# A change to a kernel

A Trainium2 kernel in raw Bass. Each change is traced through the code before it is run; then its result is given, and at the end why.

## The inputs

The reference program's inputs, by name, type and shape:

~~~text
x: float32 [3125, 256]
src: int32 [50000]
dst: int32 [50000]
edge_weight: float32 [50000]
node_vec1: float32 [3125, 1]
node_vec1_n2: float32 [3125, 1]
L0_gnn_weight: float32 [256, 256]
L0_gnn_bias: float32 [256]
L1_gnn_W1: float32 [256, 256]
L1_gnn_att_src1: float32 [4, 64]
L1_gnn_att_dst1: float32 [4, 64]
L1_gnn_b1: float32 [256]
L1_gnn_W2: float32 [256, 256]
L1_gnn_att_src2: float32 [1, 256]
L1_gnn_att_dst2: float32 [1, 256]
L1_gnn_b2: float32 [256]
L2_gnn_W_self: float32 [256, 256]
L2_gnn_W_neigh: float32 [256, 256]
L3_gnn_W: float32 [256, 256]
L3_gnn_att_src: float32 [4, 64]
L3_gnn_att_dst: float32 [4, 64]
L3_gnn_bias: float32 [256]
~~~

## The kernel

This version passes the check below. Parts that the changes do not touch are left out, as marked.

~~~python
import numpy as np
import concourse.bass as bass
from concourse import mybir
from contextlib import ExitStack
fp32 = mybir.dt.float32
bf16 = mybir.dt.bfloat16
i32 = mybir.dt.int32
u8 = mybir.dt.uint8
ALU = mybir.AluOpType
ACT = mybir.ActivationFunctionType
X = mybir.AxisListType.X
P = 128
# ... lines 13 to 18 left out
        self.engine, self.sem, self.n = engine, sem, 0
# ... lines 20 to 22 left out
    def link(self, instruction):
        self.step(instruction)
        self.engine.wait_ge(self.sem, self.n)
def gnn_kernel(nc, a, out):
    N, F = a["x"].shape
# ... lines 28 to 33 left out
    U = 8
    C = -(-(E + 1) // (P * U)) * U
    Q = C // QB
    EP = C * P
    CX = C + NT - 1
    CX = -(-CX // U) * U
# ... lines 40 to 48 left out
    GROUP = 8
    RING = 7
    PIECE = GROUP * P
    PN = C // GROUP
    assert PN % RING == 0 and E % P and Q * QB == C and POS_N % PIECES == 0 and PW <= 512 and PAD >= N and C % U == 0
# ... lines 54 to 56 left out
    one_hots = nc.dram_tensor("one_hots", (2, PN, P, PIECE), bf16, kind="Internal").ap()
# ... lines 58 to 60 left out
    def sb(stack, name, shape, dt):
        names[0] += 1
        return stack.enter_context(nc.sbuf_tensor(f"{name}_{names[0]}", shape, dt))
    def banks(stack, name, n):
        names[0] += 1
        return [stack.enter_context(nc.psum_tensor(f"{name}_{names[0]}_{i}", [P, 512], fp32)) for i in range(n)]
    def sem(stack, name):
        names[0] += 1
        s = stack.enter_context(nc.semaphore(f"{name}_{names[0]}"))
        stack.callback(lambda: nc.sync.sem_clear(s))
        return s
    with top:
# ... lines 73 to 78 left out
        gidx_d = sb(top, "gidx_d", [P, CX], fp32)
        gidx_s = sb(top, "gidx_s", [P, CX], fp32)
        local_d = sb(top, "local_d", [P, CX], fp32)
        local_s = sb(top, "local_s", [P, CX], fp32)
        w_s = sb(top, "w_s", [P, CX], fp32)
        tile_d = sb(top, "tile_d", [1, CX], i32)
        tile_s = sb(top, "tile_s", [1, CX], i32)
        begin_d = sb(top, "begin_d", [1, NT], i32)
        hot_tile = sb(top, "hot_tile", [NT, CX], bf16)
# ... lines 88 to 129 left out
        with ExitStack() as ph:
# ... lines 131 to 160 left out
            with ExitStack() as st, nc.Block() as block:
                ps = banks(st, "load", 1)
# ... lines 163 to 171 left out
                def _(sp):
# ... lines 173 to 182 left out
                    for b in range(QB):
                        n = min(Q, full - b * Q)
                        src = a["dst"]
                        sp.dma_start(order[0:n, b, :], bass.AP(src.tensor, src.offset + b * Q * P, [[P, n], [1, P + 1]])).then_inc(loaded, 16)
# ... lines 187 to 203 left out
            with ExitStack() as st, nc.Block() as block:
# ... lines 205 to 243 left out
                def _(pool):
                    with pool.If(pool.value_load(unsorted[0:1, 0:1], min_val=0, max_val=1)):
# ... lines 246 to 248 left out
                        with pool.Fori(0, COLS) as j:
                            pool.tensor_copy(i_slot[:, :], rank_di[:, bass.ds(j, 1)]).then_inc(staged, 1)
                            pool.tensor_copy(r_slot[:, :].unsqueeze(1), rec[:, bass.ds(j, 1), :]).then_inc(staged, 1)
                            pool.wait_ge(staged, 2 * j + 2)
                            pool.nop(nofuse=True)
                            pool.indirect_dma_start(out=records, out_offset=bass.IndirectOffsetOnAxis(ap=i_slot[:, :], axis=0),
                                                    in_=r_slot[:, :], in_offset=None).then_inc(sort_done, 16)
                            pool.wait_ge(sort_done, 16 * j + 16)
                        pool.sem_inc(scattered, 1)
                @block.vector
                def _(dve):
                    with dve.If(dve.value_load(unsorted[0:1, 0:1], min_val=0, max_val=1)):
# ... lines 261 to 269 left out
                        for n in range(KN):
# ... lines 271 to 273 left out
                            with dve.Fori(0, COLS) as j:
                                v.n = base + 3 * j
                                key = rows_f[:, 1, bass.ds(j, 1)]
                                v.link(dve.tensor_scalar(same[:, :], keys[:, :], key, None, ALU.is_lt, ALU.add,
                                                         accum_out=below[:, 0, bass.ds(j, 1)]))
                                v.link(dve.tensor_scalar(same[:, :], keys[:, :], key, None, ALU.is_equal))
                                v.link(dve.scalar_tensor_tensor(same[:, :], place_in[:, :], own_in[:, bass.ds(j, 1)], same[:, :],
                                                                ALU.is_lt, ALU.mult, accum_out=below[:, 1, bass.ds(j, 1)]))
                            v.n = base + 3 * COLS
                            dve.sem_inc(keys_used, 1)
# ... lines 284 to 286 left out
                        dve.sem_inc(ranked, 1)
# ... lines 288 to 291 left out
            with ExitStack() as st, nc.Block() as block:
                ps = banks(st, "edges", 6)
# ... lines 294 to 310 left out
                def _(sp):
# ... lines 312 to 319 left out
                    with nc.allow_non_contiguous_dma(reason="one value per chunk"):
# ... lines 321 to 325 left out
                        for b in range(QB):
                            n = Q if b < QB - 1 else Q - 1
                            at = b * Q + 1
                            sp.dma_start(next_first[0:n, b:b + 1],
                                         dst_padded.rearrange("(c p) -> c p", p=P)[at:at + n, 0:1]).then_inc(looked, 16)
                @block.vector
                def _(dve):
# ... lines 333 to 362 left out
                    for w in range(2):
                        v.link(dve.tensor_reduce(counts[:, w, :], hot_hi[w][:, :, :], X, ALU.add))
                    dve.sem_inc(counted, 1)
# ... lines 366 to 387 left out
                    dve.sem_inc(picks_made, 1)
                    for col, empty in ((gidx_d, 0.0), (local_d, -1.0), (gidx_s, 0.0), (local_s, -1.0), (w_s, 0.0), (tile_d, 0), (tile_s, 0)):
                        v.step(dve.memset(col[:, C:CX], empty))
                    v.link(dve.memset(hot_tile[:, C:CX], 0.0))
                    v.step(dve.tensor_copy(tile_d[:, C:C + NT - 1], iota[0:1, 1:NT]))
                    v.step(dve.tensor_copy(tile_s[:, C:C + NT - 1], iota[0:1, 1:NT]))
                    v.step(dve.tensor_scalar(hot_tile[:, C:C + NT - 1], iota[0:NT, 1:NT], part[0:NT, 0:1], None, ALU.is_equal))
                    v.link(dve.tensor_copy(hi_rep[:, 1, :], ps[4][:, 0:C]))
                    v.step(dve.tensor_scalar(hot_tile[:, 0:C], hi_rep[0:NT, 1, :], part[0:NT, 0:1], None, ALU.is_equal))
# ... lines 397 to 410 left out
                    dve.sem_inc(last_made, 1)
# ... lines 412 to 424 left out
                def _(pe):
                    pe.wait_ge(cast, 2)
                    for n, rows in enumerate((rows_f[:, 0, :], rows_f[:, 1, :], rows_w[:, :])):
                        for b in range(QB):
                            last = nc.tensor.transpose(ps[n][:, b * Q:(b + 1) * Q], rows[:, b * P:(b + 1) * P], ident[0:Q, 0:Q])
                        last.then_inc(turned, 1)
# ... lines 431 to 434 left out
                    for k in range(2):
                        for b in range(QB):
                            last = nc.tensor.matmul(ps[5][:, k * NT:(k + 1) * NT], rows_f[:, k, b * P:(b + 1) * P], begin_pick[:, 1, b, :],
                                                    start=(b == 0), stop=(b == QB - 1))
                    last.then_inc(picked, 1)
                    pe.wait_ge(last_made, 1)
                    for b in range(QB):
                        last = nc.tensor.transpose(ps[0][:, b * Q:(b + 1) * Q], last_rows[:, b, :], ident[0:Q, 0:Q])
                    last.then_inc(turned, 1)
            with ExitStack() as st, nc.Block() as block:
                ps = banks(st, "place", 4)
                hot = sb(st, "hot", [P, NT, C], bf16)
                place = sb(st, "place", [P, NT, C], fp32)
                before = sb(st, "before", [P, P], bf16)
# ... lines 449 to 477 left out
                def _(pe):
                    pe.wait_ge(const_made, 3)
                    pe.wait_ge(hot_made, 1)
                    flat = hot[:, :, :].rearrange("p t c -> p (t c)")
# ... lines 482 to 488 left out
                def _(dve):
                    v = Chain(dve, sv)
                    dve.tensor_copy(hot[:, :, :], hot_hi[0][:, :, :]).then_inc(hot_made, 1)
                    flat = place[:, :, :].rearrange("p t c -> p (t c)")
                    for n in range(PIECES):
# ... lines 494 to 499 left out
                        dve.sem_inc(placed, 1)
                    v.link(dve.tensor_tensor(place[:, :, :], place[:, :, :], hot[:, :, :], ALU.mult))
                    v.link(dve.tensor_reduce(rank[:, :], place[:, :, :].rearrange("p t c -> p c t"), X, ALU.add))
                    v.link(dve.tensor_copy(rank_i[:, :], rank[:, :]))
            with ExitStack() as st, nc.Block() as block:
# ... lines 505 to 508 left out
                hot = sb(st, "hot", [P, RING, PIECE], bf16)
# ... lines 510 to 522 left out
                ps_t = banks(st, "turn", 2)
                ps_h = banks(st, "prod", 2)
# ... lines 525 to 529 left out
                product = sem(st, "product")
# ... lines 531 to 533 left out
                TURNS = 2 * PN // RING
                @block.vector
                def _(dve):
                    v = Chain(dve, sv)
                    norm_statistics(v, stats, mv, var, rstd, shift, var_made, dev, dev_made)
                    for t in range(NT + 3):
# ... lines 540 to 544 left out
                        if 1 <= t <= NT:
                            u = t - 1
                            dve.wait_ge(turned, u + 1)
                            if u >= 2:
                                dve.wait_ge(product, u - 1)
                            dve.tensor_scalar(f_t[:, u % 2, :], ps_t[u % 2][:, 0:F], 0.0, None, ALU.max).then_inc(f_ready, 1)
                        if t >= 3:
                            u = t - 3
                            dve.wait_ge(product, u + 1)
# ... lines 554 to 557 left out
                    def one_hot(r):
                        dve.tensor_scalar(hot[:, r, :], low[:, r, :], part[:, 0:1], None, ALU.is_equal).then_inc(hot_made, 1)
# ... lines 560 to 562 left out
                    with dve.Fori(1, TURNS) as i:
# ... lines 564 to 568 left out
                def _(pe):
                    def turn(t):
# ... lines 571 to 573 left out
                        for k in range(K2):
                            last = nc.tensor.transpose(ps_t[t % 2][:, k * P:(k + 1) * P], normed[:, t % 3, k * P:(k + 1) * P], ident[:, :])
                        last.then_inc(turned, 1)
                    turn(0)
                    for t in range(NT):
                        if t + 1 < NT:
                            turn(t + 1)
# ... lines 581 to 583 left out
                        for k in range(K2):
                            last = nc.tensor.matmul(ps_h[t % 2][:, 0:F], f_t[:, t % 2, k * P:(k + 1) * P], W_sb[:, k, 0:F],
                                                    start=(k == 0), stop=(k == K2 - 1))
                        last.then_inc(product, 1)
                @block.sync
                def _(sp):
                    low_pieces = low_rows.rearrange("w (n e) -> (w n) e", e=PIECE)
                    hot_pieces = one_hots.rearrange("w n p e -> (w n) p e")
                    def load(n, r):
                        sp.dma_start(low[:, r, :], row_broadcast(low_pieces[bass.ds(n, 1), :].rearrange("o e -> (o e)"))).then_inc(low_in[r], 16)
                    def store(n, r):
                        sp.wait_ge(hot_made, n + 1)
                        sp.dma_start(hot_pieces[bass.ds(n, 1), :, :].rearrange("o p e -> p (o e)"), hot[:, r, :]).then_inc(hot_out[r], 16)
                    for r in range(RING):
                        load(r, r)
# ... lines 599 to 602 left out
                    with sp.Fori(0, TURNS - 1) as i:
                        for r in range(RING):
                            store(RING * i + r, r)
                            load(RING * i + r + RING, r)
# ... lines 607 to 613 left out
                def _(act):
                    def stage(s, c):
                        act.activation(i_slot[:, s:s + 1], rank_i[:, bass.ds(c, 1)], ACT.Copy).then_inc(staged, 1)
                        act.activation(r_slot[:, s:s + 1, :], record[:, bass.ds(c, 1), :], ACT.Copy).then_inc(staged, 1)
# ... lines 618 to 621 left out
                    with act.Fori(1, C // U) as i:
# ... lines 623 to 626 left out
                def _(pool):
                    with pool.Fori(0, C // U) as i:
                        for s in range(U):
                            pool.wait_ge(staged, 2 * U * i + 2 * s + 2)
                            pool.nop(nofuse=True)
                            pool.indirect_dma_start(out=records, out_offset=bass.IndirectOffsetOnAxis(ap=i_slot[:, s:s + 1], axis=0),
# ... lines 633 to 636 left out
            with ExitStack() as st, nc.Block() as block:
                ps = banks(st, "back", 5)
# ... lines 639 to 650 left out
                def _(pe):
                    pe.wait_ge(back, 16)
                    for k in range(3):
                        for b in range(QB):
                            last = nc.tensor.transpose(ps[k][:, b * Q:(b + 1) * Q], rec_rows[:, b, :, k], ident[0:Q, 0:Q])
                    last.then_inc(turned, 1)
                    for k in range(3):
                        for b in range(QB):
                            last = nc.tensor.matmul(ps[4][:, k * NT:(k + 1) * NT], rec_rows[:, b, :, k], begin_pick[:, 0, b, :],
                                                    start=(b == 0), stop=(b == QB - 1))
                    last.then_inc(picked, 1)
# ... lines 662 to 664 left out
                def _(dve):
# ... lines 666 to 673 left out
                    dve.sem_inc(hi_made, 1)
# ... lines 675 to 682 left out
        with ExitStack() as st, nc.Block() as block:
            ps = banks(st, "turn", 2)
            hot = sb(st, "hot", [P, 2, 4, P], fp32)
# ... lines 686 to 689 left out
            def _(dve):
                for n in range(0, NT - 1, 4):
                    u = n // 4 % 2
                    dve.tensor_tensor(hot[:, u, :, :], iota[:, :].unsqueeze(1).broadcast_to([P, 4, P]),
# ... lines 694 to 700 left out
            def _(pe):
                for n in range(0, NT - 1, 4):
# ... lines 703 to 706 left out
                    for k in range(4):
                        last = nc.tensor.transpose(ps[u][:, k * P:(k + 1) * P], hot[:, u, k, :], ident[:, :])
                    last.then_inc(turned, 1)
        h_sb = sb(top, "h_sb", [P, NT, F], fp32)
        alphas = sb(top, "alphas", [P, NT, 2 * H], fp32)
        edge_aux = sb(top, "edge_aux", [P, CX, AUX], fp32)
        def project(f_of, weights, attention, nh, put, n_puts, table, table_src, after=None):
            cols = len(weights) * F + 2 * nh
            with ExitStack() as st, nc.Block() as block:
# ... lines 716 to 727 left out
                ps_t = banks(st, "turn", 2)
                ps_h = banks(st, "prod", 2)
# ... lines 730 to 738 left out
                product = sem(st, "product")
# ... lines 740 to 749 left out
                    step = 5
                    for t in range(0, NT, step):
                        if after:
                            sp.wait_ge(finished, t + step)
                        else:
                            sp.wait_ge(taken, n_puts * (t + step))
                        sp.dma_start(table[t * P:(t + step) * P, :].rearrange("(t p) f -> p t f", p=P),
                                     table_src[:, t:t + step, :]).then_inc(stored, 16)
                    sp.wait_ge(stored, 16 * (NT // step))
                @block.tensor
                def _(pe):
                    def turn(t):
                        if t >= 2:
                            pe.wait_ge(f_ready, t - 1)
                        if f_of is None:
                            pe.wait_ge(norm_made, t + 1)
                        of = normed[:, t % RT, :] if f_of is None else f_of[:, t, :]
                        for k in range(K2):
                            last = nc.tensor.transpose(ps_t[t % 2][:, k * P:(k + 1) * P], of[:, k * P:(k + 1) * P], ident[:, :])
                        last.then_inc(turned, 1)
                    turn(0)
                    pe.wait_ge(loaded, 16 * (len(weights) + len(attention)))
                    pe.wait_ge(columns_made, 1)
                    for t in range(NT):
                        if t + 1 < NT:
                            turn(t + 1)
                        pe.wait_ge(f_ready, t + 1)
                        if t >= 2:
                            pe.wait_ge(taken, n_puts * (t - 1))
                        for k in range(K2):
                            last = nc.tensor.matmul(ps_h[t % 2][:, 0:cols], f_t[:, t % 2, k * P:(k + 1) * P], W_sb[:, k, 0:cols],
                                                    start=(k == 0), stop=(k == K2 - 1))
                        last.then_inc(product, 1)
                @block.vector
                def _(dve):
                    v = Chain(dve, sv)
                    if f_of is None:
                        norm_statistics(v, stats, mv, var, rstd, shift, var_made, dev, dev_made)
                        dve.sem_inc(scale_made, 1)
                    if attention:
                        dve.wait_ge(loaded, 16 * (len(weights) + len(attention)))
                        for k in range(K2):
                            for n in range(2):
                                v.step(dve.tensor_tensor(prod[:, n, :], W_sb[:, k, 0:F], vec[:, n, :], ALU.mult))
                            dve.wait_ge(sv, v.n)
                            for n in range(2):
                                v.step(dve.tensor_reduce(W_sb[:, k, F + n * nh:F + (n + 1) * nh],
                                                         prod[:, n, :].rearrange("p (h c) -> p h c", h=nh), X, ALU.add))
                            dve.wait_ge(sv, v.n)
                    dve.sem_inc(columns_made, 1)
                    LAG = 2
                    for t in range(NT + LAG):
                        if t < NT:
                            dve.wait_ge(turned, t + 1)
                            if t >= 2:
                                dve.wait_ge(product, t - 1)
                            dve.tensor_copy(f_t[:, t % 2, :], ps_t[t % 2][:, 0:F]).then_inc(f_ready, 1)
                        if after and t >= LAG:
                            dve.wait_ge(taken, n_puts * (t - LAG + 1))
                            after(v, t - LAG, best, left).then_inc(finished, 1)
                @block.scalar
                def _(act):
                    if f_of is None:
                        act.wait_ge(var_made, 1)
                        act.activation(dev[:, :], var[:, :], ACT.Sqrt).then_inc(dev_made, 1)
                        act.wait_ge(scale_made, 1)
                    lead = 0 if f_of is not None else RT - 1
                    for t in range(NT + lead):
                        if f_of is None and t < NT:
                            if t >= RT:
                                act.wait_ge(turned, t - RT + 1)
                            act.activation(normed[:, t % RT, :], x_sb[:, t, :], ACT.Relu, bias=shift[:, t:t + 1],
                                           scale=rstd[:, t:t + 1]).then_inc(norm_made, 1)
                        if t >= lead:
                            act.wait_ge(product, t - lead + 1)
                            put(act, t - lead, ps_h[(t - lead) % 2], taken)
        def split(v, parts, rest, table):
            dve = v.engine
            v.link(dve.tensor_copy(parts[:, 0, :, :], table))
            v.link(dve.tensor_tensor(rest[:, 0, :, :], table, parts[:, 0, :, :], ALU.subtract))
# ... lines 830 to 842 stand in the diff
                _, at = nc.values_load_multi_w_load_instructions(
                    begin_d[0:1, t0:t0 + n], engines=(engine,), min_val=0, max_val=C - 1,
                    skip_runtime_bounds_check_because="a place in the edge list, shifted")
                for k in range(n):
                    body(t0 + k, at[k])
        def look_up(nh, at_src, at_dst):
# ... lines 849 to 857 stand in the diff
                parts = sb(st, "parts", [P, 3, NT, nh], bf16)
                rest = sb(st, "rest", [P, 2, NT, nh], fp32)
                turned_parts = sb(st, "turned_parts", [NT, 3, nh, P], bf16)
# ... lines 861 to 872 stand in the diff
                dst_in = [sem(st, f"dst_in{r}") for r in range(RING)]
                src_product = sem(st, "src_product")
                dst_product = sem(st, "dst_product")
                begin_product = sem(st, "begin_product")
                turned = sem(st, "turned")
                split_made = sem(st, "split_made")
                tile_product = sem(st, "tile_product")
                met_made = sem(st, "met_made")
                met_in = sem(st, "met_in")
# ... lines 882 to 910 stand in the diff
                    dve.sem_inc(split_made, 1)
# ... lines 912 to 918 stand in the diff
                            dve.wait_ge(folded, k + 1)
                        else:
                            dve.wait_ge(masked, RING + k + 1)
                        dve.tensor_reduce(at_src[:, bass.ds(k * G, G), 0:nh], picked[:, at, :, :, 0:left], X, ALU.add).then_inc(src_summed, 1)
                    with dve.Fori(0, PN // RING) as i:
                        for n in range(RING * per_piece):
                            k = RING * per_piece * i + n
                            at = n % RING
                            dve.wait_ge(src_product, RING * per_piece + k + 1)
# ... lines 928 to 949 stand in the diff
                if folds:
                    @block.gpsimd
                    def _(pool):
                        with pool.Fori(0, PN // RING) as i:
                            for n in range(RING * per_piece):
                                k = RING * per_piece * i + n
                                of = picked[:, n % RING, :, :, :]
                                pool.wait_ge(masked, RING + k + 1)
                                pool.tensor_tensor(of[:, :, :, 0:NT - left], of[:, :, :, 0:NT - left], of[:, :, :, left:NT], ALU.add).then_inc(folded, 1)
                @block.tensor
                def _(pe):
                    for h in range(nh):
                        last = nc.tensor.transpose(ps_m[0:NT, h * P:(h + 1) * P], alphas[:, :, nh + h], ident[:, :])
# ... lines 963 to 971 stand in the diff
                    for t in range(NT - 1):
# ... lines 973 to 998 stand in the diff
                ps = banks(st, "ps", 8)
                rows = sb(st, "rows", [Q, H * QB * P], fp32)
                run_f = sb(st, "run_f", [Q, H * QB * P], fp32)
                run_b = sb(st, "run_b", [Q, H * QB * P], fp32)
                ends = sb(st, "ends", [H, 2, C], fp32)
                carry = sb(st, "carry", [H, 2, C], fp32)
                top_src = sb(st, "top_src", [P, C, H], fp32)
                turned = sem(st, "turned")
                ran = sem(st, "ran")
                carried = sem(st, "carried")
                ready = sem(st, "ready")
                exped = sem(st, "exped")
                sv = sem(st, "dve_chain")
                def rows_v(tile):
                    return tile[:, 0:L].rearrange("q (h b p) -> q h b p", h=nh, p=P)
                @block.tensor
                def _(pe):
                    for h in range(nh):
                        for b in range(QB):
                            last = nc.tensor.transpose(ps[h][0:Q, b * P:(b + 1) * P], at_src[:, b * Q:(b + 1) * Q, h], ident[:, :])
                    last.then_inc(turned, 1)
                    pe.wait_ge(ran, 1)
                    for n, (tile, p) in enumerate(((run_f, P - 1), (run_b, 0))):
                        for b in range(QB):
                            last = nc.tensor.transpose(ps[4 + n][0:nh, b * Q:(b + 1) * Q], rows_v(tile)[:, :, b, p], ident[0:Q, 0:Q])
                    last.then_inc(turned, 1)
                    pe.wait_ge(carried, 1)
                    for n in range(2):
                        for b in range(QB):
                            last = nc.tensor.transpose(ps[6 + n][0:Q, b * nh:(b + 1) * nh], carry[0:nh, n, b * Q:(b + 1) * Q],
                                                       ident[0:nh, 0:nh])
                    last.then_inc(turned, 1)
                    pe.wait_ge(ran, 2)
                    for h in range(nh):
                        for b in range(QB):
                            last = nc.tensor.transpose(ps[h][:, b * Q:(b + 1) * Q], rows_v(run_f)[:, h, b, :], ident[0:Q, 0:Q])
                    last.then_inc(turned, 1)
                @block.vector
                def _(dve):
                    v = Chain(dve, sv)
                    def runs():
                        v.step(dve.tensor_tensor_scan(run_f[:, 0:L], reset_f[:, 0:L], rows[:, 0:L], -BIG, ALU.add, ALU.max))
                        v.link(dve.tensor_tensor_scan(run_b[:, 0:L][:, ::-1], reset_b[:, 0:L][:, ::-1], rows[:, 0:L][:, ::-1], -BIG,
                                                      ALU.add, ALU.max))
                    dve.wait_ge(turned, 1)
                    for h in range(nh):
                        v.step(dve.tensor_copy(rows[:, h * QB * P:(h + 1) * QB * P], ps[h][0:Q, 0:QB * P]))
                    dve.wait_ge(sv, v.n)
                    runs()
                    dve.sem_inc(ran, 1)
                    dve.wait_ge(turned, 2)
                    v.link(dve.tensor_tensor_scan(ends[0:nh, 0, :], gate_f[0:nh, :], ps[4][0:nh, 0:C], -BIG, ALU.add, ALU.max))
                    v.link(dve.tensor_tensor_scan(ends[0:nh, 1, ::-1], gate_b[0:nh, ::-1], ps[5][0:nh, 0:C][:, ::-1], -BIG, ALU.add, ALU.max))
                    v.step(dve.tensor_tensor(carry[0:nh, 0, 1:C], ends[0:nh, 0, 0:C - 1], join_f[0:nh, 1:C], ALU.add))
                    v.step(dve.memset(carry[0:nh, 0, 0:1], -BIG))
                    v.step(dve.tensor_tensor(carry[0:nh, 1, 0:C - 1], ends[0:nh, 1, 1:C], join_b[0:nh, 0:C - 1], ALU.add))
                    v.link(dve.memset(carry[0:nh, 1, C - 1:C], -BIG))
                    dve.sem_inc(carried, 1)
                    dve.wait_ge(turned, 3)
                    for n, p in ((0, 0), (1, P - 1)):
                        v.link(dve.tensor_tensor(rows_v(rows)[:, :, :, p], rows_v(rows)[:, :, :, p],
                                                 ps[6 + n][0:Q, 0:QB * nh].rearrange("q (b h) -> q h b", h=nh), ALU.max))
                    runs()
                    v.link(dve.tensor_tensor(run_f[:, 0:L], run_f[:, 0:L], run_b[:, 0:L], ALU.max))
                    dve.sem_inc(ran, 1)
                    dve.wait_ge(turned, 4)
                    for h in range(nh):
                        v.step(dve.tensor_copy(top_src[:, :, h], ps[h][:, 0:C]))
                    dve.wait_ge(sv, v.n)
                    s, d, m = at_src[:, :, 0:nh], at_dst[:, :, 0:nh], top_src[:, :, 0:nh]
                    v.step(dve.tensor_tensor(edge_aux[:, 0:C, nh:2 * nh], m, is_last[:, :].unsqueeze(2).broadcast_to([P, C, nh]), ALU.mult))
                    v.step(dve.tensor_copy(edge_aux[:, 0:C, 2 * nh], is_last[:, :]))
                    v.step(dve.memset(edge_aux[:, C:CX, :], 0.0))
                    v.link(dve.tensor_tensor(s, s, d, ALU.add))
                    v.link(dve.scalar_tensor_tensor(s, s, NEG_SLOPE, s, ALU.mult, ALU.max))
                    v.link(dve.tensor_tensor(d, m, d, ALU.add))
                    v.link(dve.scalar_tensor_tensor(d, d, NEG_SLOPE, d, ALU.mult, ALU.max))
                    v.link(dve.tensor_tensor(s, s, d, ALU.subtract))
                    dve.sem_inc(ready, 1)
                    dve.wait_ge(exped, 1)
                    for_begins(mybir.EngineType.DVE, lambda t, c: v.step(
                        dve.tensor_copy(edge_aux[:, C + t:C + t + 1, :], edge_aux[:, bass.ds(c, 1), :])))
# ... lines 1081 to 1085 left out
        def aggregate(acc, table, index, local, tiles, weight=None, nh=0, aux=None, n_aux=0):
            W = F + n_aux
            with ExitStack() as st, nc.Block() as block:
                ps = banks(st, "ps", U)
                weighted = weight is not None or nh > 0
                rows = sb(st, "rows", [P, U, F if weighted else W], fp32)
                msg = sb(st, "msg", [P, U, W], fp32) if weighted else rows
                hot = sb(st, "hot", [P, U, P], fp32)
                i_slot = sb(st, "i_slot", [P, U], i32)
                row_in, base = slot_done, 16 * slots_used[0]
                slots_used[0] += CX // U
# ... lines 1097 to 1099 left out
                product = sem(st, "product")
                added = sem(st, "added")
                aux_put = sem(st, "aux_put")
                row_used = msg_made if weighted else product
                iters = CX // U
                AHEAD = U // 2
                @block.scalar
                def _(act):
                    with act.Fori(0, iters) as i:
                        for s in range(U):
                            act.wait_ge(row_used, U * i + s + 1)
                            act.activation(i_slot[:, s:s + 1], index[:, bass.ds(U * i + s, 1)], ACT.Copy).then_inc(staged, 1)
                            if nh:
                                act.wait_ge(product, U * i + s + 1)
                                act.activation(msg[:, s:s + 1, F:W], aux[:, bass.ds(U * i + s, 1), 0:n_aux], ACT.Copy).then_inc(aux_put, 1)
                @block.gpsimd
                def _(pool):
                    with pool.Fori(0, iters) as i:
                        for s in range(U):
                            pool.wait_ge(staged, U * i + s + 1)
                            pool.nop(nofuse=True)
                            pool.indirect_dma_start(out=rows[:, s, 0:F], out_offset=None, in_=table,
                                                    in_offset=bass.IndirectOffsetOnAxis(ap=i_slot[:, s:s + 1], axis=0)).then_inc(row_in[s], 16)
                @block.vector
                def _(dve):
                    def prepare(c, s, turn):
                        dve.tensor_scalar(hot[:, s, :], iota[:, :], local[:, bass.ds(c, 1)], None, ALU.is_equal).then_inc(hot_made, 1)
                        if not weighted:
                            return
                        dve.wait_ge(row_in[s], base + 16 * turn + 16)
                        if nh > 1:
                            m = dve.tensor_tensor(msg[:, s, 0:F].rearrange("p (h c) -> p h c", h=nh),
                                                  rows[:, s, :].rearrange("p (h c) -> p h c", h=nh),
                                                  aux[:, bass.ds(c, 1), 0:nh].rearrange("p o h -> p h o").broadcast_to([P, nh, CH]), ALU.mult)
                        elif nh == 1:
                            m = dve.tensor_scalar(msg[:, s, 0:F], rows[:, s, :], aux[:, bass.ds(c, 1), 0:1].rearrange("p o h -> p (o h)"), None, ALU.mult)
                        else:
                            m = dve.tensor_scalar(msg[:, s, 0:F], rows[:, s, :], weight[:, bass.ds(c, 1)], None, ALU.mult)
                        m.then_inc(msg_made, 1)
                    def tiles_of(c):
                        _, values = nc.values_load_multi_w_load_instructions(
                            tiles[0:1, bass.ds(c, U)], engines=(mybir.EngineType.DVE,), min_val=0, max_val=NT - 1,
                            skip_runtime_bounds_check_because="a tile is a node's number shifted, or below NT by its place")
                        return values
                    def add(c, s, t):
                        dve.wait_ge(product, c + 1 + U)
                        dve.wait_ge(added, c + U)
                        dve.tensor_tensor(acc[:, bass.ds(t, 1), 0:W], acc[:, bass.ds(t, 1), 0:W], ps[s][:, 0:W].unsqueeze(1),
                                          ALU.add).then_inc(added, 1)
                    if n_aux and not nh:
                        dve.memset(rows[:, :, F:W], 1.0).then_inc(aux_put, 1)
                    dve.memset(hot[:, 0, 0:1], 0.0).then_inc(msg_made, U)
                    dve.memset(hot[:, 0, 1:2], 0.0).then_inc(product, U)
# ... lines 1153 to 1156 left out
                    with dve.Fori(0, iters - 1) as i:
                        at = tiles_of(U * i)
                        for s in range(U):
                            n = s + AHEAD
                            prepare(U * i + n, n % U, i + n // U)
                            add(U * i + s, s, at[s])
                    at = tiles_of(U * (iters - 1))
                    for s in range(U):
# ... lines 1165 to 1167 left out
                        add(c, s, at[s])
                @block.tensor
                def _(pe):
                    if n_aux and not nh:
                        pe.wait_ge(aux_put, 1)
                    with pe.Fori(0, iters) as i:
                        for s in range(U):
# ... lines 1175 to 1183 left out
                            nc.tensor.matmul(ps[s][:, 0:W], hot[:, s, :], msg[:, s, :], start=True, stop=True).then_inc(product, 1)
        def gat_combine(acc, nh, bias, finish, temps):
            ch = F // nh
            with ExitStack() as st, nc.Block() as block:
# ... lines 1188 to 1203 left out
                def _(dve):
# ... lines 1205 to 1217 left out
                    dve.sem_inc(ready, 1)
# ... lines 1219 to 1237 left out
        def put_h(act, t, bank, taken, nh):
            act.activation(h_sb[:, t, :], bank[:, 0:F], ACT.Copy).then_inc(taken, 1)
            act.activation(alphas[:, t, 0:2 * nh], bank[:, F:F + 2 * nh], ACT.Copy).then_inc(taken, 1)
        def attention_layer(table, nh, temps_scope, bias, finish):
            with ExitStack() as st:
                at_src = sb(st, "at_src", [P, C, nh], fp32)
                at_dst = sb(st, "at_dst", [P, C, nh], fp32)
                look_up(nh, at_src, at_dst)
                edge_softmax(nh, at_src, at_dst)
# ... lines 1247 to 1266 left out
        with ExitStack() as ls:
            project(None, [a["L1_gnn_W1"]], (a["L1_gnn_att_src1"], a["L1_gnn_att_dst1"]), H,
                    lambda act, t, bank, taken: put_h(act, t, bank, taken, H), 2, tables[1], h_sb)
            def finish_elu(v, act, dve, work, done):
# ... lines 1271 to 1273 left out
                else:
                    v.link(dve.tensor_scalar(h_sb[:, :, :], work[:, :, :], 0.0, None, ALU.min))
                    dve.sem_inc(done, 1)
# ... lines 1277 to 1289 left out
        with ExitStack() as ls:
            with ExitStack() as fs:
                neigh = sb(fs, "neigh", [P, NT, F], fp32)
                def put_both(act, t, bank, taken):
                    act.activation(h_sb[:, t, :], bank[:, 0:F], ACT.Copy).then_inc(taken, 1)
                    act.activation(neigh[:, t, :], bank[:, F:2 * F], ACT.Copy).then_inc(taken, 1)
# ... lines 1296 to 1348 left out
~~~

## The check

Each version is built for the chip and then run in the instruction-level simulator with its race detector on. The run must end, and the outputs must be finite and agree with the reference within bounds. A version can fail by a data race, a semaphore race, a deadlock, NaN or inf, wrong values, a read of memory that it has not written, or a refusal by the build. The simulator fills memory that was never written with NaN and refuses most reads of bytes that still belong to an earlier tile. The race detector takes semaphore waits and drains, with what follows from them, as order. Queue order serves between TensorE's matmuls and transposes, except in the row-tile case below; on another engine it does not order a compute instruction's write after an earlier compute instruction's read, whatever the distance. It also counts as data races, when nothing orders them, two engines on one PSUM bank and 32-partition quadrant, reads included; two matmuls from different row tiles of one tiling mode into one bank and quadrant; and two Pool instructions in which different Q7 cores both read or both write the same 16 partitions, the cores being counted from each operand's start partition. A wait on an engine's compute instruction covers its earlier compute instructions. Most reads of SBUF or PSUM bytes last written under another tensor's name are refused, padding included.

## Change 1, to the kernel above

~~~diff
--- before.py
+++ after.py
@@ -830,13 +830,6 @@
             v.link(dve.tensor_copy(parts[:, 1, :, :], rest[:, 0, :, :]))
             v.link(dve.tensor_tensor(rest[:, 1, :, :], rest[:, 0, :, :], parts[:, 1, :, :], ALU.subtract))
             v.link(dve.tensor_copy(parts[:, 2, :, :], rest[:, 1, :, :]))
-        def load_pieces(queue, which, hot, hot_in, product, per_piece, beside=lambda n, r: None):
-            with queue.Fori(0, PN // RING) as i:
-                for r in range(RING):
-                    n = RING * i + r
-                    queue.wait_ge(product, per_piece * (n + 1))
-                    queue.dma_start(hot[:, r, :], one_hots[which, bass.ds(n, 1), :, :].rearrange("o p e -> p (o e)")).then_inc(hot_in[r], 16)
-                    beside(n, r)
         def for_begins(engine, body):
             for t0 in range(0, NT - 1, 8):
                 n = min(8, NT - 1 - t0)
@@ -849,9 +842,12 @@
             W = NT * nh
             G = 4 if nh > 1 else GROUP
             per_piece = GROUP // G
-            DEPTH = 4
+            BANKS = 5
+            def since_last(n):
+                turn = RING * per_piece
+                return BANKS if n >= BANKS else next(turn + n - m for m in reversed(range(turn)) if m % BANKS == n)
             KD = 3 * nh
-            folds = nh > 1
+            folds = False
             left = NT - NT // 2 if folds else NT
             lag = 3 if folds else 1
             with ExitStack() as st, nc.Block() as block:
@@ -861,12 +857,13 @@
                 turned_rest = sb(st, "turned_rest", [NT, 2, nh, P], fp32)
                 turned_al = sb(st, "turned_al", [NT, nh, P], fp32)
                 met = sb(st, "met", [P, CX, 3, nh], bf16)
+                dst_parts = sb(st, "dst_parts", [P, C, KD], bf16)
                 met_piece = sb(st, "met_piece", [P, RING, GROUP, KD], bf16)
                 hot_s = sb(st, "hot_s", [P, RING, PIECE], bf16)
                 hot_d = sb(st, "hot_d", [P, RING, PIECE], bf16)
                 picked = sb(st, "picked", [P, RING, G, nh, NT], fp32)
                 beyond = sb(st, "beyond", [P, NT - 1, nh], fp32)
-                ps_s = banks(st, "ps_s", DEPTH + 1)
+                ps_s = banks(st, "ps_s", BANKS)
                 ps_d = banks(st, "ps_d", 2)
                 ps_m = banks(st, "ps_m", 1)[0]
                 src_in = [sem(st, f"src_in{r}") for r in range(RING)]
@@ -882,29 +879,45 @@
                 masked = sem(st, "masked")
                 folded = sem(st, "folded")
                 src_summed = sem(st, "src_summed")
-                dst_summed = sem(st, "dst_summed")
+                dst_taken = sem(st, "dst_taken")
                 sv = sem(st, "dve_chain")
-                def bank_d(r):
-                    return ps_d[r % 2][:, 0:GROUP * KD]
                 @block.sync
                 def _(sp):
-                    load_pieces(sp, 0, hot_s, src_in, src_product, per_piece)
+                    with sp.Fori(0, PN // RING) as i:
+                        for r in range(RING):
+                            n = RING * i + r
+                            sp.wait_ge(src_product, per_piece * (n + 1))
+                            sp.dma_start(hot_s[:, r, :], one_hots[0, bass.ds(n, 1), :, :].rearrange("o p e -> p (o e)")).then_inc(src_in[r], 16)
                 @block.scalar
                 def _(act):
                     for n in range(KD):
                         act.wait_ge(tile_product, n + 1)
-                        act.activation(met[:, :, n // nh, n % nh], ps_s[n % (DEPTH + 1)][:, 0:CX], ACT.Copy).then_inc(met_made, 1)
+                        act.activation(met[:, :, n // nh, n % nh], ps_s[n % BANKS][:, 0:CX], ACT.Copy).then_inc(met_made, 1)
                     act.wait_ge(met_made, KD)
-                    def put_met(n, r):
+                    def load(n, r):
+                        act.dma_start(hot_d[:, r, :], one_hots[1, bass.ds(n, 1), :, :].rearrange("o p e -> p (o e)")).then_inc(dst_in[r], 16)
                         act.activation(met_piece[:, r, :, :], met[:, bass.ds(n * GROUP, GROUP), :, :].rearrange("p c k h -> p c (k h)"),
                                        ACT.Copy).then_inc(met_in, 1)
-                    load_pieces(act, 1, hot_d, dst_in, dst_product, 1, put_met)
+                    def take(n, r):
+                        act.wait_ge(dst_product, n + 1)
+                        act.activation(dst_parts[:, bass.ds(n * GROUP, GROUP), :], ps_d[r % 2][:, 0:GROUP * KD].rearrange("p (c k) -> p c k", c=GROUP),
+                                       ACT.Copy).then_inc(dst_taken, 1)
+                    for r in range(RING - 1):
+                        load(r, r)
+                    with act.Fori(0, PN // RING - 1) as i:
+                        for r in range(RING):
+                            take(RING * i + r, r)
+                            load(RING * i + r + RING - 1, (r + RING - 1) % RING)
+                    for r in range(RING):
+                        take(PN - RING + r, r)
+                        if r == 0:
+                            load(PN - 1, RING - 1)
                 @block.vector
                 def _(dve):
                     v = Chain(dve, sv)
                     v.link(dve.memset(picked[:, 0, 0, 0, :], 0.0))
                     dve.sem_inc(src_product, RING * per_piece)
-                    dve.sem_inc(dst_product, RING)
+                    dve.sem_inc(dst_taken, 2)
                     dve.wait_ge(turned, 1)
                     v.link(dve.tensor_copy(turned_al[:, :, :].rearrange("t h p -> t (h p)"), ps_m[0:NT, 0:nh * P]))
                     split(v, turned_parts, turned_rest, turned_al[:, :, :])
@@ -912,7 +925,6 @@
                     split(v, parts, rest, alphas[:, :, 0:nh])
                     dve.sem_inc(split_made, 1)
                     dve.sem_inc(src_summed, RING)
-                    dve.sem_inc(dst_summed, RING)
                     dve.sem_inc(masked, RING)
                     def add_up(k, at):
                         if folds:
@@ -928,22 +940,17 @@
                             dve.wait_ge(src_summed, k + 1)
                             dve.tensor_tensor(
                                 picked[:, at, :, :, :].rearrange("p c h t -> p c t h"),
-                                ps_s[n % (DEPTH + 1)][:, 0:G * W].rearrange("p (c t h) -> p c t h", c=G, h=nh),
+                                ps_s[n % BANKS][:, 0:G * W].rearrange("p (c t h) -> p c t h", c=G, h=nh),
                                 hot_hi[0][:, :, bass.ds(k * G, G)].rearrange("p t c -> p c t").unsqueeze(3).broadcast_to([P, G, NT, nh]),
                                 ALU.mult).then_inc(masked, 1)
-                            if n % per_piece == 0:
-                                r = n // per_piece
-                                m = RING * i + r
-                                dve.wait_ge(dst_product, RING + m + 1)
-                                dve.tensor_reduce(at_dst[:, bass.ds(m * GROUP, GROUP), 0:nh],
-                                                  bank_d(r).rearrange("p (c k h) -> p c h k", c=GROUP, k=3), X, ALU.add).then_inc(dst_summed, 1)
                             if n >= lag:
                                 add_up(k - lag, (n - lag) % RING)
                         for n in range(RING * per_piece - lag, RING * per_piece):
                             add_up(RING * per_piece * i + n, n % RING)
                     dve.wait_ge(begin_product, 1)
                     v.link(dve.tensor_reduce(beyond[:, :, :], ps_m[:, 0:(NT - 1) * KD].rearrange("p (c k h) -> p c h k", k=3, h=nh), X, ALU.add))
-                    dve.wait_ge(dst_summed, RING + PN)
+                    dve.wait_ge(dst_taken, PN + 2)
+                    v.link(dve.tensor_reduce(at_dst[:, :, :], dst_parts[:, :, :].rearrange("p c (k h) -> p c h k", k=3), X, ALU.add))
                     for_begins(mybir.EngineType.DVE, lambda t, c: v.link(
                         dve.tensor_tensor(at_dst[:, bass.ds(c, 1), 0:nh], at_dst[:, bass.ds(c, 1), 0:nh], beyond[:, t:t + 1, :], ALU.add)))
                     dve.wait_ge(src_summed, RING + PN * per_piece)
@@ -963,9 +970,9 @@
                     last.then_inc(turned, 1)
                     pe.wait_ge(split_made, 1)
                     for n in range(KD):
-                        if n > DEPTH:
-                            pe.wait_ge(met_made, n - DEPTH)
-                        nc.tensor.matmul(ps_s[n % (DEPTH + 1)][:, 0:CX], turned_parts[:, n // nh, n % nh, :], hot_tile[:, :],
+                        if n >= BANKS:
+                            pe.wait_ge(met_made, n - BANKS + 1)
+                        nc.tensor.matmul(ps_s[n % BANKS][:, 0:CX], turned_parts[:, n // nh, n % nh, :], hot_tile[:, :],
                                          start=True, stop=True).then_inc(tile_product, 1)
                     pe.wait_ge(met_made, KD)
                     pe.wait_ge(split_made, 2)
@@ -973,26 +980,27 @@
                         last = nc.tensor.matmul(ps_m[:, t * KD:(t + 1) * KD], hot_begin[:, t, :],
                                                 met[:, C + t, :, :].rearrange("p k h -> p (k h)"), start=True, stop=True)
                     last.then_inc(begin_product, 1)
+                    def destinations(turn, r):
+                        pe.wait_ge(dst_in[r], 16 * turn + 16)
+                        pe.wait_ge(met_in, RING * turn + r + 1)
+                        pe.wait_ge(dst_taken, RING * turn + r + (2 if r == 0 else 1))
+                        for g in range(GROUP):
+                            last = nc.tensor.matmul(ps_d[r % 2][:, g * KD:(g + 1) * KD], hot_d[:, r, g * P:(g + 1) * P],
+                                                    met_piece[:, r, g, :], start=True, stop=True)
+                        last.then_inc(dst_product, 1)
                     with pe.Fori(0, PN // RING) as i:
                         for r in range(RING):
-                            m = RING * i + r
-                            pe.wait_ge(dst_in[r], 16 * i + 16)
-                            pe.wait_ge(dst_summed, m + RING)
-                            pe.wait_ge(met_in, m + 1)
-                            for g in range(GROUP):
-                                last = nc.tensor.matmul(bank_d(r)[:, g * KD:(g + 1) * KD], hot_d[:, r, g * P:(g + 1) * P],
-                                                        met_piece[:, r, g, :], start=True, stop=True)
-                            last.then_inc(dst_product, 1)
                             pe.wait_ge(src_in[r], 16 * i + 16)
                             for j in range(per_piece):
                                 n = per_piece * r + j
-                                at = n % (DEPTH + 1)
-                                pe.wait_ge(masked, RING * per_piece * i + n + 1 + RING - DEPTH)
+                                at = n % BANKS
+                                pe.wait_ge(masked, RING * per_piece * i + n + 1 + RING - since_last(n))
                                 for g in range(G):
                                     for k in range(3):
                                         last = nc.tensor.matmul(ps_s[at][:, g * W:(g + 1) * W], hot_s[:, r, (j * G + g) * P:(j * G + g + 1) * P],
                                                                 parts[:, k, :, :].rearrange("p t h -> p (t h)"), start=(k == 0), stop=(k == 2))
                                 last.then_inc(src_product, 1)
+                            destinations(i, r)
         def edge_softmax(nh, at_src, at_dst):
             L = nh * QB * P
             with ExitStack() as st, nc.Block() as block:
~~~

### Trace

1. Hunks in order.
   - `load_pieces` is deleted.
   - `DEPTH = 4` becomes `BANKS = 5` plus `since_last`, and `folds` becomes False for every `nh`.
   - `dst_parts` [P, C, KD] bf16 is added.
   - `ps_s` keeps five banks.
   - `dst_summed` becomes `dst_taken`, and `bank_d` is dropped.
   - The sync queue gets its source loop inline.
   - The scalar queue gets `load` and `take`. It loads `hot_d` and `met_piece`, and it drains `ps_d` into `dst_parts`.
   - The vector queue seeds `dst_taken` with 2, drops the `dst_product` and `dst_summed` seeds, drops the per-piece reduce from `ps_d`, and adds one final reduce.
   - The tensor queue runs the source piece first and `destinations` after it, with new waits.

2. Names. `load_pieces`, `DEPTH`, `bank_d` and `dst_summed` have no remaining use in the printed lines. Lines left out elsewhere cannot be judged. `folded` is still allocated and now goes unused. The Pool block under `if folds:` vanishes, and so does the vector wait on `folded`, because `add_up` takes the branch `dve.wait_ge(masked, RING + k + 1)`.

3. Folding off, `nh` = 4: does the vector loop still agree with itself? `left` = NT, so the reduce covers all NT columns of `picked`, and `lag` = 1.
   - Trip n = 0 only masks. n = 1 masks and sums k−1. n = 13 masks and sums 12, and the closing loop sums 13.
   - Masking into slot n % 7 waits `src_summed` >= k+1. With the seed of 7, this means sum k−7 is done, which was that slot's previous reader. 14 is a multiple of 7, so slots continue across turns.
   - The sum waits `masked` >= 7+k+1, the mask of k itself, so the same-engine read after write is ordered.
   - At most one term per row is non-zero, so order of addition does not matter.

4. Source banks. The old loop also had `pe.wait_ge(dst_summed, m + RING)`, which covered earlier vector reads of `ps_s`. That wait is removed. Does `masked` alone cover them?
   - `nh` > 1: the turn is 14. For n = 0..3 the last users are m = 10..13, distance 4. For n = 4 the last user is 9, distance 9. For n >= 5 the distance is 5.
   - The wait value is 14i+n+1+7−d. Mask k−d brings `masked` to 7+(k−d)+1, the same number.
   - `nh` = 1: the turn is 7. n = 0 follows 5 and n = 1 follows 6, distance 2. n = 2, 3, 4 follow themselves at distance 7. n = 5, 6 have distance 5. The value again matches.
   - First trips: `nh` = 1, n = 0 waits 6, n = 1 waits 7, n = 2 waits 3; all are met by the seed of 7. n = 5 waits 8, the mask of 0. For `nh` = 4, n = 0 waits 4, n = 4 waits 3, n = 5 waits 8.
   - The first writes after the `met` phase follow `pe.wait_ge(met_made, KD)`, so the scalar reads of these banks are finished.
   
   Each bank's reader is covered exactly, with no slack and no gap.

5. The `met` phase: `if n >= BANKS: wait met_made, n - BANKS + 1`. n = 5 waits 1, the copy of matmul 0 from bank 0. n = 11 waits 7, the copy of matmul 6 from bank 1. These are right, and equal to the old values.

6. Destination banks. `ps_d[r % 2]` with seven pieces a turn makes r = 6 and the next r = 0 share bank 0. Is the reader covered there?
   - After take of piece p, `dst_taken` is 2+p+1.
   - r = 0, m = 7t: wait m+2 means pieces up to m−1 are taken, the r = 6 piece included.
   - r = 1: wait m+1 covers up to m−2. Bank 1 was last used at r = 5, which is m−3.
   - r >= 2: the last user is m−2, covered.
   - Turn 0: r = 0 waits 2 and r = 1 waits 2, both from the seed; r = 2 waits 3, the take of piece 0.
   
   The scalar read and the next tensor write are ordered in every case. The vector engine no longer reads `ps_d`, so no second reader remains.

7. Semaphore race on `dst_taken`: the vector engine adds 2 and the scalar engine adds 1 per piece. The first scalar increment needs `dst_product` >= 1, which needs the first `destinations`, which waits `dst_taken` >= 2. The seed therefore precedes every scalar increment. `dst_product` now has only tensor increments, and `met_in` only scalar ones.

8. `hot_d` and `met_piece` slots.
   - The prologue loads 0..5 into slots 0..5. The loop does take(7i+r), then load 7i+r+6 into (r+6) % 7. i = 0, r = 0 loads 6 into slot 6. r = 1 loads 7 into slot 0, after `wait_ge(dst_product, 2)`, while slot 0's reader was piece 0 (product 1).
   - The last trip, i = PN/7−2, r = 6, loads PN−2 into slot 5. The tail loads PN−1 into slot 6 after take(PN−7). Slot 6 was last read by PN−8, already taken.
   - Each load follows a take of piece n−6, and the slot's former reader was n−7, so both the DMA write and the activation write come after the read. The earlier DMA into the slot landed before that, as `dst_in[r]` >= 16·turn+16 was waited by the tensor engine.
   - `dst_in[r]` holds one DMA in flight at a time, so two DMAs cannot fill one count, the hazard the Trainium skill's DMA page describes.

9. Deadlock. `destinations` for m needs load m, issued after take(m−6), which needs product m−5: earlier work. At r = 0 it needs take(m−1), which needs product m: also earlier. Scalar order before take(m−1) holds load(m+4), with no wait of its own. The source path's own waits in the loop need only sync loads (n = 7 waits 8·per_piece, seed 7·per_piece plus piece 0) and vector masks, neither of which itself waits on a scalar-engine semaphore; on the tensor queue it also stands behind the `destinations` of earlier pieces, which is earlier work. The vector engine reaches `dst_taken` >= PN+2 only after its loop, when PN takes can all finish. No cycle appears.

10. `dst_parts`: who writes, and is bf16 enough? `take` writes eight chunks per piece for n = 0..PN−1, so C chunks of KD values, all before `dve.wait_ge(dst_taken, PN + 2)`. `ps_d` columns 0:96 (`nh` = 4) are all written by eight matmuls with `start=True, stop=True`. Each product selects at most one bf16 value through the one-hot, so the fp32 result is a bf16 value and the cast loses nothing. The layout is (k h) in `met_piece` and in the final "p c (k h) -> p c h k". The sum over k goes to fp32 `at_dst`, so no low-precision output arises. The narrow write lands in SBUF, so the 4-byte PSUM write rule from the Trainium skill's PSUM page does not apply.

11. After the final reduce, `v.link` orders `for_begins` additions behind it, and `beyond` is reduced earlier with a link. `at_dst` has shape [P, C, nh], matching the operand.

12. Space. `dst_parts` adds 2·C·KD bytes per partition, and CX <= 512 from the `ps_s` width keeps that to at most 12 KiB for twelve columns. The total depends on lines left out and cannot be formed. PSUM stays at 5+2+1 = 8 banks.

13. Weighing. No fault emerged. The riskiest new access is the r = 0 write into `ps_d[0]` right behind r = 6, closed by `(2 if r == 0 else 1)` in the `dst_taken` wait; next is the `ps_s` reuse, closed by `since_last(n)`. The residual doubt is SBUF space. The forecast is that the version passes.

Verdict before the run: it passes the check (chance of passing: 88 in 100).

### Result

The version passed the check.

## Why change 1 passed

A near version failed with a data race:

~~~text
PsumBankConflict: PSUM bank conflict (core 0): PE WRITE(ps_s_332_0) and the earlier DVE READ(ps_s_332_0) both use PSUM bank 0, partitions 0-31, and nothing orders them: the earlier instruction is DVE instruction #3433 and engine PE is only synchronized with DVE instructions through #3429.
Prior Instruction I-6808 : DVE TensorTensor out=[dt.float32@picked_330_set+1000:[[1400, 128], [1, 200]]] in=[dt.float32@ps_s_332_0_set:[[512, 128], [1, 200]], dt.uint8@hot_hi_6_set:R[DVE_tmp_6811][[9800, 128], [1, 8], [392, 25]]] op=AluOpType.mult  update:S[masked_357]++1
[cut]
~~~

From that version to this one (the hunks that bear on the fault; 3 others are left out):

~~~diff
--- before.py
+++ after.py
@@ -843,5 +843,8 @@
             G = 4 if nh > 1 else GROUP
             per_piece = GROUP // G
-            DEPTH = 4
+            BANKS = 5
+            def since_last(n):
+                turn = RING * per_piece
+                return BANKS if n >= BANKS else next(turn + n - m for m in reversed(range(turn)) if m % BANKS == n)
             KD = 3 * nh
             folds = False
@@ -938,5 +941,5 @@
                             dve.tensor_tensor(
                                 picked[:, at, :, :, :].rearrange("p c h t -> p c t h"),
-                                ps_s[n % (DEPTH + 1)][:, 0:G * W].rearrange("p (c t h) -> p c t h", c=G, h=nh),
+                                ps_s[n % BANKS][:, 0:G * W].rearrange("p (c t h) -> p c t h", c=G, h=nh),
                                 hot_hi[0][:, :, bass.ds(k * G, G)].rearrange("p t c -> p c t").unsqueeze(3).broadcast_to([P, G, NT, nh]),
                                 ALU.mult).then_inc(masked, 1)
@@ -991,6 +994,6 @@
                             for j in range(per_piece):
                                 n = per_piece * r + j
-                                at = n % (DEPTH + 1)
-                                pe.wait_ge(masked, RING * per_piece * i + n + 1 + RING - DEPTH)
+                                at = n % BANKS
+                                pe.wait_ge(masked, RING * per_piece * i + n + 1 + RING - since_last(n))
                                 for g in range(G):
                                     for k in range(3):
~~~

`ps_s` reuse is where the near version broke: its bank is `n % BANKS`, but `n` restarts each turn. With `nh` = 1 the turn is 7, so the next turn's n = 0 takes bank 0 only two pieces after n = 5.

The near version waited for `RING * per_piece * i + n + 1 + RING - DEPTH`: at i = 1, n = 0 that is 11, the mask of piece 3 (seed 7). The bank's reader, piece 5, brings `masked` to 13. The message fits: `picked` +1000 with 200 elements per slot is slot 5, and the vector engine alternates masks and sums, so #3429 is likely the mask of piece 3 and #3433 that of piece 5.

Here `since_last(0)` is 2, the wait is 13, and the read is ordered; n = 1 waits for 14, the mask of piece 6.

In the kernel before the change, `pe.wait_ge(dst_summed, m + RING)` covered this: the destination reduce of m−1 follows that piece's mask on the vector engine, and a wait on an engine's compute instruction covers its earlier compute instructions. Removing it exposed the fixed distance.

The deciding rule, two engines on one bank and quadrant must be ordered, stands in the check, the message and the Trainium skill's PSUM page, which reports a collision as an error on the chip.

The trace in hindsight. The forecast was right. Step 4 decided it: it asked whether `masked` alone covers what the removed `dst_summed` wait covered, and found distance 2 for `nh` = 1 at n = 0 and 1. Recounted, its distances and waits hold.

Not one step is false. Step 13 ranks the `ps_d` write at r = 0 first and `ps_s` second; the near run broke in `ps_s`.

Steps 3, 4, 5, 10 and 12 take `nh` = 4 from lines left out. The pass settles step 12's doubt about SBUF space and step 2's about leftover names in unprinted lines.

To carry over. When a removed wait lets a rotating-buffer wait stand alone, recount the reuse distance across the loop's wrap for every parameter set, since a bank count that does not divide the turn gives shorter distances there.
